# A change to a kernel

A Trainium2 kernel in Tile for eight cores. Each change is traced through the code before it is run; then its result is given, and at the end why.

## The inputs

From the reference program:

~~~python
kernel_name = 'mk_conv_preact_d2_conv_nhwc192_r2_d35baf'
~~~

The reference program's inputs, by name, type and shape, before any split over the cores:

~~~text
x: bfloat16 [2, 128, 128, 96]
L0_conv_w_qkv: bfloat16 [1, 1, 96, 288]
L0_conv_b_qkv: bfloat16 [288]
L0_conv_w_dw: bfloat16 [3, 3, 1, 288]
L0_conv_b_dw: bfloat16 [288]
L0_conv_temperature: bfloat16 [1, 4, 1, 1]
L0_conv_w_out: bfloat16 [1, 1, 96, 96]
L0_conv_b_out: bfloat16 [96]
~~~

## The kernel

This version passes the check below.

~~~python
import contextlib
import numpy as np
import concourse.bass as bass
from concourse import mybir
from concourse.libnrt import PhysicalAddress, get_dma_mask_from_physical, logical_to_physical_core_id
ET = mybir.EngineType
ALU = mybir.AluOpType
ACTF = mybir.ActivationFunctionType
AX = mybir.AxisListType
BF = mybir.dt.bfloat16
F16 = mybir.dt.float16
F32 = mybir.dt.float32
I32 = mybir.dt.int32
G8 = [list(range(8))]
MAGIC = 192.0
BIG = 1.0e30
def input_shard_spec():
    return {}
def _np_bf(a):
    import ml_dtypes
    return np.ascontiguousarray(a).astype(ml_dtypes.bfloat16)
def _consts():
    c = {}
    tab = np.zeros((8, 128, 8), np.float32)
    for r in range(8):
        tab[r, :, 0] = float(r % 4 != 0)
        tab[r, :, 1] = float(r % 4 != 3)
        tab[r, :, 2] = float(r >= 4)
        tab[r, :, 3] = -float(r % 4 == 0)
        tab[r, :, 4] = -float(r % 4 == 3)
        tab[r, :, 5] = -1.0
        tab[r, 0, 5] = -float(r % 4 == 0)
        tab[r, 33, 5] = -float(r % 4 == 3)
    c["tab"] = tab
    idf = np.eye(128, dtype=np.float32)
    ch = np.arange(96)
    g3 = (ch[:, None] // 3 == ch[None, :] // 3).astype(np.float32) / 49152.0
    hmask = np.where(ch[:, None] // 24 == ch[None, :] // 24, 0.0, -BIG).astype(np.float32)
    blk = np.zeros((128, 128), np.float32)
    for t in range(4):
        blk[32 * t:32 * t + 24, 32 * t:32 * t + 32] = 0.5
    big = np.full((128, 3, 24, 3), -BIG, np.float32)
    wgt = np.zeros((128, 3, 24, 3), np.float32)
    dlt = np.zeros((128, 24, 3), np.float32)
    sel = np.zeros((128, 4, 8, 3, 3), np.float32)
    for t in range(4):
        for a in range(24):
            h, ki = divmod(a, 3)
            p = 32 * t + a
            dlt[p, a, :] = 1.0
            sel[p, t, h, ki, :] = 1.0
            for kj in range(3):
                f = h * 9 + ki * 3 + kj
                for b in range(24):
                    h2, ki2 = divmod(b, 3)
                    for kj2 in range(3):
                        f2 = h2 * 9 + ki2 * 3 + kj2
                        wgt[p, 2 - kj, b, kj2] = (8 - f2 % 8) * 16384 + ((t * 8 + h2) * 3 + ki2) * 96 + kj2
                        if f // 8 == f2 // 8 and f != f2:
                            big[p, 2 - kj, b, kj2] = 0.0
    c["cf1"] = np.concatenate([idf, np.pad(g3, ((0, 32), (0, 0))), np.pad(hmask, ((0, 32), (0, 0)))], axis=1)
    c["cf"] = np.concatenate([
        blk, big.reshape(128, -1), wgt.reshape(128, -1), dlt.reshape(128, -1)], axis=1)
    cw = np.array([min(i, 2, 127 - i) + 1 for i in range(128)], np.float32)
    cc = np.array([min(i, 2, 95 - i) + 1 for i in range(96)], np.float32)
    sh = np.zeros((128, 3, 128), np.float32)
    for ki in range(3):
        for i in range(126):
            sh[i, ki, i + ki] = 1.0
            sh[126, ki, i + ki] = -MAGIC
    c["cb1"] = _np_bf(idf)
    c["cb"] = _np_bf(np.concatenate([sh.reshape(128, -1), sel.reshape(128, -1)], axis=1))
    c["cnt"] = np.ascontiguousarray(cw[:, None] * cc[None, :])
    hm = np.zeros((4, 96), np.float32)
    for i in range(96):
        hm[i // 24, i] = 1.0
    c["hm"] = hm
    c["one"] = _np_bf(np.ones((1, 72 * 94), np.float32))
    return c
def _runs(j):
    res = []
    f, end = 8 * j, 8 * j + 8
    while f < end:
        u, kj = divmod(f, 3)
        if kj == 0 and end - f >= 3:
            n = (end - f) // 3
            res.append((u, n, 0, 3, f - 8 * j))
            f += 3 * n
        else:
            n = min(3 - kj, end - f)
            res.append((u, 1, kj, n, f - 8 * j))
            f += n
    return res
def kernel(tc, ins, outs):
    nc = tc.nc
    C = _consts()
    cd = {k: nc.inline_tensor(v, name="cst_" + k) for k, v in C.items()}
    x = ins["x"].rearrange("b h w c -> (b h) w c")
    of = outs[0].rearrange("b h w c -> (b h) w c")
    w_qkv = ins["L0_conv_w_qkv"].rearrange("a b c o -> (a b c) o")
    b_qkv = ins["L0_conv_b_qkv"].rearrange("(a o) -> a o", a=1)
    w_dw = ins["L0_conv_w_dw"].rearrange("a b c o -> c (a b o)")
    b_dw = ins["L0_conv_b_dw"].rearrange("(a o) -> a o", a=1)
    temp = ins["L0_conv_temperature"].rearrange("a h b c -> h (a b c)")
    w_out = ins["L0_conv_w_out"].rearrange("a b c o -> (a b c) o")
    b_out = ins["L0_conv_b_out"].rearrange("(a o) -> a o", a=1)
    pid = nc.sync.partition_id()
    pida = nc.scalar.partition_id()
    pidv = nc.vector.partition_id()
    v = nc.vector
    act = nc.scalar
    pe = nc.tensor
    gp = nc.gpsimd
    with tc.sbuf_pool(name="sb", bufs=1) as P, tc.sbuf_pool(name="sb2", bufs=2) as P2, contextlib.ExitStack() as ctx:
        ph1 = contextlib.ExitStack()
        P1 = ph1.enter_context(tc.sbuf_pool(name="sb1", bufs=1))
        man = contextlib.ExitStack()
        man.enter_context(tc.manual_schedule(engines={ET.PE, ET.DVE, ET.Activation, ET.SP}))
        xs = P.tile([128, 35, 97], BF, name="xs")
        s1 = P1.tile([128, 34, 97], BF, name="s1")
        s2 = P1.tile([128, 34, 97], BF, name="s2")
        cb1 = P.tile([128, 128], BF, name="cb1")
        cf1 = P.tile([128, 320], F32, name="cf1")
        tabt = P.tile([128, 8], F32, name="tabt")
        v.memset(xs[:, :, 96:97], 1.0)
        for q in range(4):
            nc.sync.dma_start(out=xs[:, 1 + 8 * q:9 + 8 * q, 0:96],
                              in_=x[bass.ds(pid * 32 + 8 * q, 8), :, :].rearrange("h w c -> w h c"))
        act.dma_start(out=cb1[:], in_=cd["cb1"][:, :])
        act.dma_start(out=xs[:, 33:35, 0:96], in_=x[bass.ds((pida * 32 + 32) % 256, 2), :, :].rearrange("h w c -> w h c"))
        act.dma_start(out=tabt[:], in_=cd["tab"][bass.ds(pida, 1), :, :].rearrange("a p f -> (a p) f"))
        act.dma_start(out=xs[:, 0:1, 0:96], in_=x[bass.ds((pida * 32 + 255) % 256, 1), :, :].rearrange("h w c -> w h c"))
        wq = P.tile([97, 288], BF, name="wq")
        dwb = P1.tile([97, 9, 288], BF, name="dwb")
        mh = P.tile([128, 2], F32, name="mh")
        gp.memset(mh[:], -0.5)
        sb1 = P.tile([97, 2], F32, name="sb1")
        gp.memset(sb1[:], 1.0)
        onesb = P.tile([128, 128], BF, name="onesb")
        gp.memset(onesb[:], 1.0)
        xT = P1.tile([97, 36, 130], BF, name="xT")
        gp.memset(xT[:, 0:1, :], 0.0)
        gp.memset(xT[:, 35:36, :], 0.0)
        gp.memset(xT[:, :, 0:1], 0.0)
        gp.memset(xT[:, :, 129:130], 0.0)
        ones = P.tile([128, 128], F32, name="ones")
        gp.memset(ones[:], 1.0)
        x1b = P.tile([128, 32, 97], BF, name="x1b")
        gp.memset(x1b[:, :, 96:97], 1.0)
        gp.dma_start(out=cf1[:], in_=cd["cf1"][:, :])
        gp.dma_start(out=wq[0:96, :], in_=w_qkv)
        gp.dma_start(out=wq[96:97, :], in_=b_qkv)
        bdw = P.tile([97, 288], BF, name="bdw")
        gp.dma_start(out=bdw[96:97, :], in_=b_dw)
        mt = P.tile([97, 96], BF, name="mt")
        gp.dma_start(out=mt[96:97, :], in_=b_out)
        wo = P.tile([96, 96], BF, name="wo")
        gp.dma_start(out=wo[:], in_=w_out)
        tmp4 = P.tile([4, 1], BF, name="tmp4")
        gp.dma_start(out=tmp4[:], in_=temp)
        hm = P.tile([4, 96], F32, name="hm")
        gp.dma_start(out=hm[:], in_=cd["hm"][:, :])
        idb = cb1[:]
        idf = cf1[:, 0:128]
        g3 = cf1[0:96, 128:224]
        hmask = cf1[0:96, 224:320]
        tmf = P.tile([4, 1], F32, name="tmf")
        gp.tensor_copy(tmf[:], tmp4[:])
        vS = P1.tile([97, 32, 128], BF, name="vS")
        for q in range(4):
            lo, hi = 8 * q, (8 * q + 8 if q < 3 else 34)
            if q == 3:
                v.tensor_scalar(xs[:, 33:35, :], xs[:, 33:35, :], tabt[:, 1:2], None, ALU.mult)
                v.tensor_scalar(xs[:, 0:1, :], xs[:, 0:1, :], tabt[:, 0:1], None, ALU.mult)
            nc.sync.dma_start(out=s1[0:127, lo:hi, :], in_=xs[1:128, 1 + lo:1 + hi, :])
        for q in range(4):
            lo, hi = 8 * q, (8 * q + 8 if q < 3 else 34)
            nc.sync.dma_start(out=s2[0:126, lo:hi, :], in_=xs[2:128, 1 + lo:1 + hi, :])
        cb = P.tile([128, C["cb"].shape[1]], BF, name="cb")
        cnt = P.tile([128, 96], F32, name="cnt")
        cf = P.tile([128, C["cf"].shape[1]], F32, name="cf")
        idh = P.tile([128, 128], F16, name="idh")
        gp.tensor_copy(idh[:], cb1[:])
        o = 0
        sh = cb[:, o:o + 384].rearrange("p (a b) -> p a b", a=3); o += 384
        sel = cb[:, o:o + 288].rearrange("p (a b) -> p a b", b=3); o += 288
        o = 0
        blk = cf[:, o:o + 128]; o += 128
        bigm = cf[:, o:o + 216].rearrange("p (a b c) -> p a b c", a=3, b=24); o += 216
        wgt = cf[:, o:o + 216].rearrange("p (a b c) -> p a b c", a=3, b=24); o += 216
        dlt = cf[:, o:o + 72].rearrange("p (b c) -> p b c", b=24); o += 72
        W9 = P1.tile([97, 9, 288], BF, name="W9")
        Wp = P1.tile([97, 9, 288], BF, name="Wp")
        W9f = W9[:].rearrange("p a b -> p (a b)")
        Wpf = Wp[:].rearrange("p a b -> p (a b)")
        TX = [P1.tile([97, 16, 130], BF, name=f"TX{k}") for k in range(4)]
        us = P1.tile([97, 3, 96], F32, name="us")
        U1 = P1.tile([97, 3, 96], BF, name="U1")
        U2 = P1.tile([97, 3, 96], BF, name="U2")
        def rowtransform(k):
            a, b, op = ((1, 3, ALU.subtract), (2, 3, ALU.add), (3, 2, ALU.subtract), (2, 4, ALU.subtract))[k]
            v.tensor_tensor(TX[k][:], xT[:, a:a + 31:2, :], xT[:, b:b + 31:2, :], op)
        def wtransform():
            g = [Wp[:, 3 * k:3 * k + 3, 192:288] for k in range(3)]
            v.tensor_tensor(us[:], g[0], g[2], ALU.add)
            v.tensor_tensor(U1[:], us[:], g[1], ALU.add)
            v.tensor_tensor(U2[:], us[:], g[1], ALU.subtract)
        def stats_payload(ptile, name):
            pay = P.tile([96, 2], F32, name=name)
            junk = P.tile([96, 96], F32, name=name + "j")
            act.copy(pay[:, 0:1], ptile[0:96, 96:97])
            v.scalar_tensor_tensor(junk[:], ptile[0:96, 0:96], 1.0, idf[0:96, 0:96], ALU.mult, ALU.mult, accum_out=pay[:, 1:2])
            return pay
        def exchange(pay, n, name):
            gat = P.tile([96, 8, n], F32, name=name)
            with tc.collective(replica_groups=G8, shared_outs=[gat[:]], sems=1) as cc:
                inc = cc.remote_dma_broadcast_einops(gat[:], pay[:], remote_sem=cc.sems[0], repeat="R p f -> S p R f")
                cc.wait_inc(cc.sems[0], inc, acquire=[gat[:]])
            return gat
        def total(gat, n, name):
            tot = P.tile([96, n], F32, name=name + "t")
            v.tensor_reduce(tot[:], gat[:, bass.ds((pidv // 4) * 4, 4), :].rearrange("p r f -> p f r"), axis=AX.X, op=ALU.add)
            return tot
        def rstd_mean(ps, name, out):
            mv = P.tile([96, 2], F32, name=name + "mv")
            v.tensor_copy(mv[:], ps)
            msq = P.tile([96, 1], F32, name=name + "q")
            v.tensor_tensor(msq[:], mv[:, 0:1], mv[:, 0:1], ALU.mult)
            v.scalar_tensor_tensor(msq[:], mv[:, 1:2], 1e-5, msq[:], ALU.add, ALU.subtract)
            gp.tensor_tensor(out[:, 0:1], msq[:], mh[0:96, 0:1], ALU.pow)
            return mv
        HD = [(0, 0), (1, 0), (2, 0), (0, 1), (1, 1), (2, 1), (1, -1), (2, -1), (0, 2), (1, 2), (2, 2), (1, -2), (2, -2)]
        Ab = P1.tile([97, 13, 97], BF, name="Ab")
        with tc.psum_pool(name="ps_m", bufs=1) as PM:
            with tc.psum_pool(name="ps_a", bufs=1) as PA:
                st1 = PA.tile([97, 97], F32, name="st1")
                A0 = PA.tile([97, 2, 97], F32, name="A0")
                A1 = PA.tile([97, 3, 97], F32, name="A1")
                A2 = PA.tile([97, 3, 97], F32, name="A2")
                Am1 = PA.tile([97, 2, 97], F32, name="Am1")
                Am2 = PA.tile([97, 2, 97], F32, name="Am2")
                Dm = P.tile([97, 97], BF, name="Dm")
                nm_ = [0]
                def mtile():
                    nm_[0] += 1
                    return PM.tile([128, 512], F32, name=f"m{nm_[0] % 2}")
                def mA(which, h):
                    f, l = h == 0, h == 31
                    if which == 0:
                        pe.matmul(A0[:], xs[:, 1 + h, :], xs[:, 2 + h:4 + h, :], start=f, stop=l)
                    elif which == 1:
                        pe.matmul(A1[:], xs[0:127, 1 + h, :], s1[0:127, h:h + 3, :], start=f, stop=l)
                    elif which == 2:
                        pe.matmul(A2[:], xs[0:126, 1 + h, :], s2[0:126, h:h + 3, :], start=f, stop=l)
                    elif which == 3:
                        pe.matmul(Am1[:], s1[0:127, h, :], xs[0:127, 2 + h:4 + h, :], start=f, stop=l)
                    else:
                        pe.matmul(Am2[:], s2[0:126, h, :], xs[0:126, 2 + h:4 + h, :], start=f, stop=l)
                def tr(i):
                    n = 8 if i < 4 else 2
                    mb_ = mtile()[0:97, :].bitcast(BF).rearrange("p (a b) -> p a b", b=128)
                    for k in range(n):
                        src = 1 + 8 * i + k if i < 4 else (0, 33)[k]
                        pe.transpose(mb_[:, k, :], xs[:, src, :], idb)
                    if i == 4:
                        act.copy(xT[:, 1, 1:129], mb_[:, 0, :])
                        act.copy(xT[:, 34, 1:129], mb_[:, 1, :])
                    elif i % 2 == 0:
                        act.copy(xT[:, 2 + 8 * i:10 + 8 * i, 1:129], mb_)
                    else:
                        v.tensor_copy(xT[:, 2 + 8 * i:10 + 8 * i, 1:129], mb_)
                def wmul(i):
                    v.tensor_tensor(W9[:, 3 * i:3 * i + 3, :], dwb[:, 3 * i:3 * i + 3, :],
                                    wq[:].unsqueeze(1).broadcast_to([97, 3, 288]), ALU.mult)
                    if i == 1:
                        v.tensor_tensor(W9[96:97, 4, :], W9[96:97, 4, :], bdw[96:97, :], ALU.add)
                def gn1():
                    tot1 = total(gat1, 2, "gat1")
                    m = mtile()
                    pe.matmul(m[0:96, 0:2], g3, tot1[:], start=True, stop=True)
                    mv = rstd_mean(m[0:96, 0:2], "g1", sb1[0:96, :])
                    v.tensor_scalar(Dm[:], idf[0:97, 0:97], sb1[:, 0:1], None, ALU.mult)
                    v.scalar_tensor_tensor(Dm[0:96, 96:97], mv[:, 0:1], -1.0, sb1[0:96, 0:1], ALU.mult, ALU.mult)
                def wprime(i):
                    m = mtile()
                    pe.matmul(m[0:97, 0:432], Dm[:], W9f[:, 432 * i:432 * i + 432], start=True, stop=True)
                    if i % 2 == 0:
                        act.copy(Wpf[:, 432 * i:432 * i + 432], m[0:97, 0:432])
                    else:
                        v.tensor_copy(Wpf[:, 432 * i:432 * i + 432], m[0:97, 0:432])
                for q in range(4):
                    for h in range(8 * q, 8 * q + 8):
                        pe.matmul(st1[:], xs[:, 1 + h, :], xs[:, 1 + h, :], start=(h == 0), stop=(h == 31))
                    tr(q)
                    if q == 0:
                        act.dma_start(out=dwb[:].rearrange("p a b -> p (a b)"), in_=w_dw.broadcast_to([97, 2592]))
                pay1 = stats_payload(st1, "pay1")
                gat1 = exchange(pay1, 2, "gat1")
                act.activation(Ab[:, 0, :], st1[:], ACTF.Copy, scale=0.5)
                tr(4)
                for h in range(32):
                    mA(0, h)
                for i in range(3):
                    wmul(i)
                v.tensor_copy(Ab[:, 1:3, :], A0[:])
                rowtransform(1)
                rowtransform(2)
                for h in range(32):
                    if h == 26:
                        gn1()
                    mA(1, h)
                act.copy(Ab[:, 3:6, :], A1[:])
                for h in range(32):
                    if h >= 10 and h % 4 == 2:
                        wprime((h - 10) // 4)
                    mA(3, h)
                v.tensor_copy(Ab[:, 6:8, :], Am1[:])
                wtransform()
                rowtransform(0)
                act.dma_start(out=vS[96:97, :, :].rearrange("p a b -> p (a b)"), in_=cd["one"][:, 0:4096])
                act.dma_start(out=cb[:], in_=cd["cb"][:, :])
                act.dma_start(out=cnt[:], in_=cd["cnt"][:, :])
                act.dma_start(out=cf[:], in_=cd["cf"][:, :])
                for h in range(16):
                    mA(2, h)
                ph = [mtile() for i in range(2)]
                for k in range(3):
                    pe.matmul(ph[0][:, 0:192], xT[:, 2, k:k + 128], Wp[:, 6 + k, 0:192], start=(k == 0), stop=(k == 2))
                for k in range(3):
                    pe.matmul(ph[0][:, 192:384], xT[:, 33, k:k + 128], Wp[:, k, 0:192], start=(k == 0), stop=(k == 2))
                for k in range(3):
                    pe.matmul(ph[1][0:34, 0:192], xT[:, k:k + 34, 1], Wp[:, 3 * k + 2, 0:192], start=(k == 0), stop=(k == 2))
                for k in range(3):
                    pe.matmul(ph[1][0:34, 192:384], xT[:, k:k + 34, 128], Wp[:, 3 * k, 0:192], start=(k == 0), stop=(k == 2))
                nph = P1.tile([128, 4, 192], BF, name="nph")
                rph = P1.tile([128, 4, 288], BF, name="rph")
                grp = [(ph[0], 0, 128, 3), (ph[0], 192, 128, 4), (ph[1], 0, 34, 5), (ph[1], 192, 34, 5)]
                for i, (pt, co, n, tcol) in enumerate(grp):
                    v.tensor_scalar(nph[0:n, i, :], pt[0:n, co:co + 192], tabt[0:n, tcol:tcol + 1], None, ALU.mult)
                for i in range(2):
                    n = (128, 34)[i]
                    pv = ph[i][0:n, 0:384].rearrange("p (a b) -> p a b", b=192)
                    act.copy(rph[0:n, 2 * i:2 * i + 2, 0:96], pv[:, :, 0:96])
                    act.activation(rph[0:n, 2 * i:2 * i + 2, 96:288], pv, ACTF.Copy, scale=0.5)
                for h in range(16, 32):
                    mA(2, h)
                v.tensor_copy(Ab[:, 8:11, :], A2[:])
                rowtransform(3)
                for h in range(32):
                    mA(4, h)
                act.copy(Ab[:, 11:13, :], Am2[:])
            with tc.psum_pool(name="ps_y", bufs=1) as PY:
                Yp = [PY.tile([97, 2, 192], F32, name=f"yp{i}") for i in range(5)]
                gk = PY.tile([96, 288], F32, name="gk")
                Y = P1.tile([97, 9, 192], BF, name="Y")
                for t9 in range(9):
                    ty, tx = divmod(t9, 3)
                    use = [(i, (ty - dy) * 3 + tx - dx) for i, (dy, dx) in enumerate(HD)
                           if 0 <= ty - dy < 3 and 0 <= tx - dx < 3]
                    for n_, (i, tp) in enumerate(use):
                        pe.matmul(Yp[t9 // 2][:, t9 % 2, :], Ab[:, i, :], Wp[:, tp, 0:192], start=(n_ == 0), stop=(n_ == len(use) - 1))
                    if t9 % 2 == 1 or t9 == 8:
                        b_ = t9 // 2
                        w_ = 2 if t9 % 2 else 1
                        if b_ % 2 == 0:
                            act.copy(Y[:, 2 * b_:2 * b_ + w_, :], Yp[b_][:, 0:w_, :])
                        else:
                            v.tensor_copy(Y[:, 2 * b_:2 * b_ + w_, :], Yp[b_][:, 0:w_, :])
                for i, (pt, co, n, tcol) in enumerate(grp):
                    pe.matmul(gk[:, 0:192].rearrange("p (a b) -> p a b", b=96), nph[0:n, i, 96:192],
                              rph[0:n, i, :].rearrange("p (a b) -> p a b", b=96)[:, 0:3:2, :], start=(i == 0), stop=False)
                for t9 in range(9):
                    pe.matmul(gk[:, 0:192], Wp[:, t9, 96:192], Y[:, t9, :], start=False, stop=False)
                    pe.matmul(gk[:, 0:96], Y[:, t9, 96:192], Wp[:, t9, 0:96], start=False, stop=(t9 == 8))
                for i, (pt, co, n, tcol) in enumerate(grp):
                    pe.matmul(gk[:, 192:288], nph[0:n, i, 0:96], rph[0:n, i, 96:192], start=(i == 0), stop=False)
                for t9 in range(9):
                    pe.matmul(gk[:, 192:288], Wp[:, t9, 0:96], Y[:, t9, 0:96], start=False, stop=(t9 == 8))
                pay2 = P.tile([96, 98], F32, name="pay2")
                junk2 = P.tile([96, 96], F32, name="junk2")
                act.copy(pay2[:, 0:96], gk[:, 0:96])
                v.scalar_tensor_tensor(junk2[:], gk[:, 96:192], 1.0, idf[0:96, 0:96], ALU.mult, ALU.mult, accum_out=pay2[:, 96:97])
                v.scalar_tensor_tensor(junk2[:], gk[:, 192:288], 1.0, idf[0:96, 0:96], ALU.mult, ALU.mult, accum_out=pay2[:, 97:98])
        gat2 = exchange(pay2, 98, "gat2")
        x1 = P.tile([128, 32, 96], F32, name="x1")
        with tc.psum_pool(name="ps_d", bufs=1) as PD, tc.psum_pool(name="ps_v", bufs=1) as PV, tc.psum_pool(name="ps_o", bufs=2) as PO:
            defer = []
            def vunits():
                for g in range(4):
                    ts = {}
                    e = vS[0:96, 8 * g:8 * g + 8, :].rearrange("p (a b) c -> p b a c", b=2)
                    for k in (1, 2, 0, 3):
                        pv = PV.tile([128, 4, 128], F32, name=f"pv{k}")[0:96]
                        for kx in range(3):
                            w_ = (Wp[:, kx, 192:288], U1[:, kx, :], U2[:, kx, :], Wp[:, 6 + kx, 192:288])[k]
                            pe.matmul(pv, w_, TX[k][:, 4 * g:4 * g + 4, kx:kx + 128], start=(kx == 0), stop=(kx == 2))
                        ad = v if g == 0 or (g == 3 and k == 3) else gp
                        if k in (1, 2):
                            ts[k] = P2.tile([96, 4, 128], F32, name=f"ve{k}")
                            act.activation(ts[k][:], pv, ACTF.Copy, scale=0.5)
                        elif k == 0:
                            ts[0] = P2.tile([96, 4, 128], F32, name="ve0")
                            v.tensor_tensor(ts[0][:], ts[1][:], pv, ALU.add)
                            ad.tensor_tensor(e[:, 0], ts[0][:], ts[2][:], ALU.add)
                        else:
                            ts[3] = P2.tile([96, 4, 128], F32, name="ve3")
                            v.tensor_tensor(ts[3][:], ts[1][:], pv, ALU.subtract)
                            if g:
                                ad.tensor_tensor(e[:, 1], ts[3][:], ts[2][:], ALU.subtract)
                            else:
                                defer.append(lambda e=e, ts=ts: v.tensor_tensor(e[:, 1], ts[3][:], ts[2][:], ALU.subtract))
                        yield
            vu = vunits()
            def vnext(n):
                for i in range(n):
                    next(vu)
            st2 = PD.tile([96, 97], F32, name="st2")
            def oproj(b, e):
                if b < 4:
                    po = PO.tile([128, 4, 128], F32, name="po")[:, :, 0:96]
                else:
                    po = PV.tile([128, 4, 128], F32, name=f"pv{(1, 2, 0, 3)[b - 4]}")[:, :, 0:96]
                pe.matmul(po, idb, xs[:, 1 + 4 * b:5 + 4 * b, 0:96], start=True, stop=False)
                for i in range(4):
                    pe.matmul(po[:, i, :], vS[:, 4 * b + i, :], mt[:], start=False, stop=(i == 3))
                act.copy(x1b[:, 4 * b:4 * b + 4, 0:96], po)
                return lambda: (v.tensor_copy if e is v else act.copy)(x1[:, 4 * b:4 * b + 4, :], po)
            def ostat(b):
                for i in range(4):
                    r = 4 * b + i
                    pe.matmul(st2[:], x1b[:, r, 0:96], x1b[:, r, :], start=(r == 0), stop=(r == 31))
            tps = PD.tile([96, 96], F32, name="lp")
            pe.matmul(tps[:, 0:1], hm[:], tmf[:], start=True, stop=True)
            t96 = P.tile([96, 1], F32, name="t96")
            v.tensor_copy(t96[:], tps[:, 0:1])
            vnext(6)
            tot2 = total(gat2, 98, "gat2")
            rn = P.tile([96, 2], F32, name="rn")
            v.tensor_scalar(rn[:], tot2[:, 96:98], 2.0, 1e-24, ALU.mult, ALU.max)
            gp.tensor_tensor(rn[:], rn[:], mh[0:96, 0:2], ALU.pow)
            rqt = P.tile([96, 1], F32, name="rqt")
            v.tensor_tensor(rqt[:], rn[:, 1:2], t96[:], ALU.mult)
            dk = P.tile([96, 96], F32, name="dk")
            v.tensor_scalar(dk[:], idf[0:96, 0:96], rn[:, 0:1], None, ALU.mult)
            defer.pop()()
            vnext(3)
            lp = PD.tile([96, 96], F32, name="lp")
            pe.matmul(lp[:], tot2[:, 0:96], dk[:], start=True, stop=True)
            lg = P.tile([96, 96], F32, name="lg")
            v.scalar_tensor_tensor(lg[:], lp[:], rqt[:], hmask, ALU.mult, ALU.add)
            nm = P.tile([96, 1], F32, name="nm")
            v.tensor_reduce(nm[:], lg[:], axis=AX.X, op=ALU.max, negate=True)
            ex = P.tile([96, 96], F32, name="ex")
            ssum = P.tile([96, 1], F32, name="ssum")
            act.activation(ex[:], lg[:], ACTF.Exp, bias=nm[:], scale=1.0, accum_out=ssum[:])
            rs = P.tile([96, 1], F32, name="rs")
            v.reciprocal(rs[:], ssum[:])
            pr = P.tile([96, 96], BF, name="pr")
            v.tensor_scalar(pr[:], ex[:], rs[:], None, ALU.mult)
            vnext(3)
            mtp = PD.tile([96, 96], F32, name="lp")
            pe.matmul(mtp[:], pr[:], wo[:], start=True, stop=True)
            v.tensor_copy(mt[0:96, :], mtp[:])
            for b in range(4):
                vnext(1)
                oproj(b, act)()
            for b in range(2):
                ostat(b)
            late = [oproj(b, v) for b in range(4, 6)]
            for b in range(2, 4):
                ostat(b)
            late += [oproj(b, v) for b in range(6, 8)]
            for b in range(4, 8):
                ostat(b)
            for f in late:
                f()
            pay3 = stats_payload(st2, "pay3")
        ph1.close()
        gat3 = exchange(pay3, 2, "gat3")
        sqd = P.tile([96, 1], F32, name="sqd")
        act.activation(sqd[:], ssum[:], ACTF.Sqrt)
        tot3 = total(gat3, 2, "gat3")
        GS = P.tile([128, 4, 8, 3, 96], F16, name="GS")
        base = P.tile([128, 32, 96], BF, name="base")
        cntb = P.tile([128, 96], F32, name="cntb")
        gp.tensor_scalar(cntb[:], cnt[:], tabt[:, 2:3], None, ALU.mult)
        P6 = ctx.enter_context(tc.sbuf_pool(name="sb6", bufs=1))
        fl2 = [P6.tile([128, 72, 94], BF, name=f"fl{k}") for k in range(2)]
        for k in range(2):
            nc.sync.dma_start(out=fl2[k][126:127, :, :].rearrange("p a b -> p (a b)"), in_=cd["one"][:, :])
        GA = GS[:].rearrange("p t h k c -> p t (h k) c")
        c8 = P.tile([128, 36], F32, name="c8")
        offi = P.tile([1, 2, 20], I32, name="offi")
        PH = ctx.enter_context(tc.psum_pool(name="ps_h", bufs=1))
        bets = [PH.tile([128, 336], F32, name=f"bet{p}") for p in range(2)]
        rq_ = PH.tile([128, 2, 216], F32, name="rq")
        rqs = [rq_[:, p, :] for p in range(2)]
        for p in range(2):
            v.memset(bets[p][64 * p:64 * p + 64, :], 0.0)
        with tc.psum_pool(name="ps_f", bufs=1) as PF, tc.psum_pool(name="ps_g", bufs=3) as PG:
            mb = PF.tile([128, 2, 96], F32, name="mb")
            warm = PF.tile([96, 512], F32, name="warm")
            for k in range(2):
                tk = tot3[:, k:k + 1]
                pe.matmul(mb[:, k, :], bass.AP(tensor=tk.tensor, offset=tk.offset, ap=[list(tk.ap[0]), [0, 128]]), g3, start=True, stop=True)
            mbs = P.tile([128, 2, 96], F32, name="mbs")
            var = P.tile([128, 96], F32, name="var")
            act.activation(var[:], mb[:, 0, :], ACTF.Square)
            v.scalar_tensor_tensor(var[:], mb[:, 1, :], 1e-5, var[:], ALU.add, ALU.subtract)
            act.activation(var[:], var[:], ACTF.Sqrt)
            v.reciprocal(mbs[:, 1, :], var[:])
            v.tensor_tensor(mbs[:, 0, :], mb[:, 0, :], mbs[:, 1, :], ALU.mult)
            def gn2(e, t, h0, h1):
                n = h1 - h0
                gt = P2.tile([128, 8, 96], F32, name="gt" + "01"[e is gp])
                e.tensor_tensor(gt[:, 0:n, :], x1[:, 8 * t + h0:8 * t + h1, :], mbs[:, 1, :].unsqueeze(1).broadcast_to([128, n, 96]), ALU.mult)
                e.tensor_tensor(GS[:, t, h0:h1, 0, :], gt[:, 0:n, :], mbs[:, 0, :].unsqueeze(1).broadcast_to([128, n, 96]), ALU.subtract)
            def shift1(t):
                nc.sync.dma_start(out=GS[0:127, t, :, 1, :], in_=GS[1:128, t, :, 0, :])
            def warmup(n):
                for i in range(n):
                    pe.matmul(warm[:, 0:480], GS[:, 0, 0, 0, :], GS[:, 0, 0:5, 0, :], start=True, stop=True)
            def shift(t, ki, e, ks=(0, 1)):
                for k in ks:
                    pg = PG.tile([128, 4, 96], F32, name="pg")
                    pe.matmul(pg[0:126, :, :], idh[:, ki:ki + 126], GS[:, t, 4 * k:4 * k + 4, 0, :], start=True, stop=True)
                    (act.copy if e is act else v.tensor_copy)(GS[0:126, t, 4 * k:4 * k + 4, ki, :], pg[0:126, :, :])
            def gram(p, lo, hi):
                et = bets[p][:, 120:336].rearrange("p (a b c) -> p a b c", a=3, b=24)
                bt = bets[p][:, 0:120].rearrange("p (a b) -> p a b", b=5)
                if lo == 2:
                    for kj, c_, first, last in ((0, 0, 1, 0), (0, 1, 0, 1), (1, 1, 1, 0), (1, 94, 0, 1), (2, 94, 1, 0), (2, 95, 0, 1)):
                        for t in (2 * p, 2 * p + 1):
                            pe.matmul(et[32 * t:32 * t + 24, 2 - kj, :, :], GA[0:126, t, :, c_], GA[0:126, t, :, c_ - kj:c_ - kj + 3],
                                      start=bool(first), stop=bool(last), tile_position=(0, 32 * t))
                for c_ in range(lo, hi):
                    for t in (2 * p, 2 * p + 1):
                        pe.matmul(bt[32 * t:32 * t + 24, :, :], GA[0:126, t, :, c_], GA[0:126, t, :, c_ - 2:c_ + 3],
                                  start=(c_ == 2), stop=(c_ == 93), tile_position=(0, 32 * t))
            def argmin(p):
                lo, hi = 64 * p, 64 * p + 64
                q = slice(lo, hi)
                gm = P.tile([128, 3, 24, 3], F32, name=f"gm{p}")
                ets = P.tile([128, 216], F32, name=f"ets{p}")
                act.copy(ets[q], bets[p][q, 120:336])
                if p:
                    yield None
                b0 = bets[p][q, 0:120].rearrange("p (a b) -> p a b", b=5)[:, 0:24, 0:3]
                bs = bass.AP(tensor=b0.tensor, offset=b0.offset, ap=[list(b0.ap[0]), [1, 3], list(b0.ap[1]), [1, 3]])
                v.tensor_tensor(gm[q], bs, ets[q].rearrange("p (a b c) -> p a b c", a=3, b=24), ALU.add)
                dg = P.tile([128, 24, 3], F32, name=f"dg{p}")
                g0 = gm[q, 0, :, :]
                gd = bass.AP(tensor=g0.tensor, offset=g0.offset + 2 * 72, ap=[list(g0.ap[0]), [3, 24], [-71, 3]])
                v.tensor_tensor(dg[q], gd, dlt[q], ALU.mult)
                sq = rqs[p][q, 144:216]
                yield lambda: pe.matmul(sq, blk[q, lo:hi], dg[q].rearrange("p a b -> p (a b)"), start=True, stop=True)
                D = P.tile([128, 3, 72], F32, name=f"D{p}")
                v.tensor_tensor(D[q].rearrange("p a b -> p (a b)"), gm[q].rearrange("p a b c -> p (a b c)"),
                                bigm[q].rearrange("p a b c -> p (a b c)"), ALU.add)
                v.tensor_tensor(D[q], D[q], sq.unsqueeze(1).broadcast_to([64, 3, 72]), ALU.subtract)
                yield None
                mx = P.tile([128, 3], F32, name=f"mx{p}")
                v.tensor_reduce(mx[q], D[q], axis=AX.X, op=ALU.max)
                wgv = wgt.rearrange("p a b c -> p a (b c)")
                for k in range(3):
                    v.scalar_tensor_tensor(D[q, k, :], D[q, k, :], mx[q, k:k + 1], wgv[q, k, :], ALU.is_equal, ALU.mult)
                yield None
                nn = P.tile([128, 3], F32, name=f"nn{p}")
                v.tensor_reduce(nn[q], D[q], axis=AX.X, op=ALU.max)
                ns = P.tile([128, 48, 3], F32, name=f"ns{p}")
                n0 = nn[q]
                nr = bass.AP(tensor=n0.tensor, offset=n0.offset + 2, ap=[list(n0.ap[0]), [0, 48], [-1, 3]])
                v.tensor_tensor(ns[q], sel[q, 48 * p:48 * p + 48, :], nr, ALU.mult)
                rr = rqs[p][:, 0:144]
                yield lambda: pe.matmul(rr, ones[q], ns[q].rearrange("p a b -> p (a b)"), start=True, stop=True)
                rr = rr.rearrange("p (a b) -> p a b", b=8)
                um = P.tile([128, 18], F32, name=f"um{p}")
                v.tensor_reduce(um[:], rr, axis=AX.X, op=ALU.min)
                umi = P.tile([1, 18], I32, name=f"umi{p}")
                v.tensor_copy(umi[:], um[0:1, :])
                v.tensor_scalar(offi[0:1, p, 0:18], umi[:], 16383, None, ALU.bitwise_and)
                yield None
                ec = P.tile([128, 18, 8], F32, name=f"ec{p}")
                cp = c8[:, 18 * p:18 * p + 18]
                v.tensor_tensor(ec[:], rr, um[:].unsqueeze(2).broadcast_to([128, 18, 8]), ALU.is_equal)
                v.tensor_reduce(cp, ec[:], axis=AX.X, op=ALU.add)
                v.tensor_scalar(cp, cp, 0.125, None, ALU.mult)
                yield None
            gn2(gp, 1, 4, 8)
            gn2(v, 0, 0, 4)
            gn2(v, 0, 4, 8)
            gn2(v, 1, 0, 4)
            gn2(gp, 3, 4, 8)
            for i in range(1):
                pe.matmul(warm[:, 0:192], mbs[:, 0, :], mbs[:].rearrange("p a b -> p (a b)"), start=True, stop=True)
            for k in range(2):
                shift(0, 1, act, (k,))
                shift(0, 2, act, (k,))
            warmup(1)
            shift(1, 1, v)
            shift(1, 2, act, (0,))
            warmup(1)
            shift(1, 2, act, (1,))
            warmup(2)
            gn2(v, 2, 0, 8)
            gn2(v, 3, 0, 4)
            shift1(2)
            shift1(3)
            for t in range(4):
                bt_ = P2.tile([128, 8, 96], F32, name="bt_")
                gp.tensor_tensor(bt_[:], GS[:, t, :, 0, :], cntb[:].unsqueeze(1).broadcast_to([128, 8, 96]), ALU.mult)
                gp.tensor_tensor(base[:, 8 * t:8 * t + 8, :], bt_[:], x1[:, 8 * t:8 * t + 8, :], ALU.add)
            gram(0, 2, 94)
            am = argmin(0)
            f = next(am)
            shift(2, 2, act)
            shift(3, 2, act)
        lands = []
        chunks = []
        for t in range(4):
            for (h0, h1) in ([(0, 1), (1, 2), (2, 4), (4, 6), (6, 8)], [(0, 2), (2, 4), (4, 6), (6, 8)], [(0, 2), (2, 4), (4, 6), (6, 8)], [(0, 4), (4, 7), (7, 8)])[t]:
                chunks.append((t, h0, h1))
        lands = [nc.dram_tensor(f"land{n}", [8, h1 - h0, 128, 96], BF) for n, (t, h0, h1) in enumerate(chunks)]
        GF = GS[:].rearrange("p t h k c -> p (t h k c)")
        BIAS = MAGIC - 0.5
        mg = P.tile([128, 1], F32, name="mg")
        v.memset(mg[:], BIAS)
        with tc.sbuf_pool(name="sb5", bufs=8) as P5, \
                tc.sbuf_pool(name="sb4", bufs=8) as P4, tc.psum_pool(name="ps_z", bufs=3) as PZ, tc.psum_pool(name="ps_k", bufs=1) as PK:
            man.close()
            man.enter_context(tc.manual_schedule(engines={ET.PE, ET.DVE, ET.Activation, ET.SP, ET.Pool}))
            cc = ctx.enter_context(tc.collective(replica_groups=G8, shared_outs=[l_[:, :, :, :] for l_ in lands], sems=len(chunks)))
            fls = {}
            regs = {}
            ON_POOL = range(1, 36, 2)
            ON_DVE = ()
            wm = PK.tile([96, 512], F32, name="wm")
            def keep(n):
                for i in range(n):
                    pe.matmul(wm[:, 0:485], x1b[:, 0, 0:96], x1b[:, 0:5, :].rearrange("p a b -> p (a b)"), start=True, stop=True)
            def product(t, j):
                if j == 0:
                    fls[t] = fl2[t % 2]
                i = 9 * t + j
                p, ii = divmod(i, 18)
                if ii == 0:
                    _, regs[p] = nc.values_load_multi_w_load_instructions(
                        offi[0:1, p, 0:18], engines=(ET.DVE,), min_val=0, max_val=9216 - 94,
                        skip_runtime_bounds_check_because="each offset is one of the constants in wgt, all within the bounds")
                pr_ = P4.tile([128, 8, 94], F16, name="pr_")
                mu = GF[0:126, bass.ds(regs[p][ii], 94)]
                gu = GS[0:126, t, :, :, :].rearrange("p h k c -> p (h k) c")
                for (u, nu, kj, nkj, q) in _runs(j):
                    i0 = gu[:, u:u + nu, :]
                    oo = pr_[0:126, q:q + nu * nkj, :].rearrange("p (a b) c -> p a b c", a=nu)
                    if nu == 1:
                        ap0 = bass.AP(tensor=i0.tensor, offset=i0.offset + kj, ap=[list(i0.ap[0]), [1, nkj], [1, 94]])
                        v.tensor_tensor(oo[:, 0], ap0, mu.unsqueeze(1).broadcast_to([126, nkj, 94]), ALU.mult)
                    else:
                        ap0 = bass.AP(tensor=i0.tensor, offset=i0.offset + kj, ap=[list(i0.ap[0]), list(i0.ap[1]), [1, nkj], [1, 94]])
                        v.tensor_tensor(oo, ap0, mu.unsqueeze(1).unsqueeze(1).broadcast_to([126, nu, nkj, 94]), ALU.mult)
                if i == 0:
                    next(am0)
                dst = fls[t][0:126, 8 * j:8 * j + 8, :]
                if i in ON_POOL:
                    gp.tensor_scalar(dst, pr_[0:126, :, :], c8[0:126, i:i + 1], BIAS, ALU.mult, ALU.add)
                elif i in ON_DVE:
                    v.tensor_scalar(dst, pr_[0:126, :, :], c8[0:126, i:i + 1], BIAS, ALU.mult, ALU.add)
                else:
                    act.activation(dst, pr_[0:126, :, :], ACTF.Identity, bias=mg[0:126, :], scale=c8[0:126, i:i + 1])
                if i == 2:
                    next(am)
            def fold(n):
                t, h0, h1 = chunks[n]
                nh = h1 - h0
                flk = fls[t][:].rearrange("p (h k) c -> p h k c", k=9)
                pz = PZ.tile([128, 4, 96], F32, name="pz")
                pe.matmul(pz[:, 0:nh, :].rearrange("p a b -> p (a b)"), idb, base[:, 8 * t + h0:8 * t + h1, :].rearrange("p a b -> p (a b)"), start=True, stop=False)
                for k in range(9):
                    ki, kj = divmod(k, 3)
                    pe.matmul(pz[:, 0:nh, kj:kj + 94], sh[0:127, ki, :], flk[0:127, h0:h1, k, :], start=False, stop=(k == 8))
                return pz
            def send(n, pz):
                t, h0, h1 = chunks[n]
                nh = h1 - h0
                res = P5.tile([128, 4, 96], BF, name="res")
                act.copy(res[:, 0:nh, :], pz[:, 0:nh, :])
                for arm in tc.SwitchCoreId([ET.Pool, ET.SP], n=256):
                    r = arm.logical % 8
                    b0 = arm.logical - r
                    tp = logical_to_physical_core_id(b0, arm.node_id_4)
                    pa = PhysicalAddress.from_phys(tp, node_id=arm.node_id_4)
                    masks = [get_dma_mask_from_physical(logical_to_physical_core_id(b0 + k, arm.node_id_4), tp) for k in range(8)]
                    if r:
                        dst, src = lands[n][r].rearrange("h w c -> w h c"), res[:, 0:nh, :]
                        cc.remote_dma(dst, src, remote_sem=cc.sems[n],
                                      pid=pa.pnc, routing_id=pa.rid, dma_engine_mask=masks[r])
                    else:
                        cc.wait_entry_barrier(synchronizes=[lands[n][:, :, :, :]])
                        nc.sync.dma_start(out=of[8 * t + h0:8 * t + h1].rearrange("h w c -> w h c"), in_=res[:, 0:nh, :])
                        cc.wait_inc(cc.sems[n], sum(bin(m).count("1") for m in masks[1:]), acquire=[lands[n][:, :, :, :]])
                        ov_ = of.rearrange("(k t h) w c -> t k h (w c)", t=4, h=8)
                        nc.sync.dma_start(out=ov_[t, 1:8, h0:h1], in_=lands[n][1:8].rearrange("k h w c -> k h (w c)"))
            f()
            next(am)
            next(am)
            f = next(am)
            gram(1, 2, 26)
            f()
            next(am)
            gram(1, 26, 94)
            am0, am = am, argmin(1)
            pend = []
            nxt = 0
            for i in range(36):
                t, j = divmod(i, 9)
                product(t, j)
                for q in range((8, 10, 11, 13, 15, 17).count(i)):
                    f = next(am)
                    if f:
                        f()
                if pend and pend[0][0] <= i:
                    send(*pend.pop(0)[1:])
                while nxt < len(chunks) and 8 * (i - 9 * chunks[nxt][0]) + 8 >= 9 * chunks[nxt][2]:
                    pend.append((i + (2, 2, 3, 2, 2, 2, 2, 2, 2, 3, 3, 3, 3, 4)[min(nxt, 13)], nxt, fold(nxt)))
                    keep({0: 1, 1: 1, 2: 2, 3: 1, 4: 3, 5: 1}.get(nxt, 0))
                    nxt += 1
            for p_ in pend:
                send(*p_[1:])
            man.close()
~~~

## The check

Each version is built for the chip and then run in the instruction-level simulator with its race detector on. The run must end, and the outputs must be finite and agree with the reference within bounds. A version can fail by a data race, a semaphore race, a deadlock, NaN or inf, wrong values, a read of memory that it has not written, or a refusal by the build. The simulator fills memory that was never written with NaN and refuses most reads of bytes that still belong to an earlier tile. Tile gives a tile its slot at its first write; tiles of one tag take their slots in the order in which the code first writes them, while other ready work may be reordered; a deadlock over slots is found when the kernel is built. The race detector takes semaphore waits and drains, with what follows from them, as order. Queue order serves between TensorE's matmuls and transposes, except in the row-tile case below; on another engine it does not order a compute instruction's write after an earlier compute instruction's read, whatever the distance. It also counts as data races, when nothing orders them, two engines on one PSUM bank and 32-partition quadrant, reads included; two matmuls from different row tiles of one tiling mode into one bank and quadrant; and two Pool instructions in which different Q7 cores both read or both write the same 16 partitions, the cores being counted from each operand's start partition. A wait on an engine's compute instruction covers its earlier compute instructions. Most reads of SBUF or PSUM bytes last written under another tensor's name are refused, padding included.

## Change 1, to the kernel above

~~~diff
--- before.py
+++ after.py
@@ -574,14 +574,25 @@
                 rr = rqs[p][:, 0:144]
                 yield lambda: pe.matmul(rr, ones[q], ns[q].rearrange("p a b -> p (a b)"), start=True, stop=True)
                 rr = rr.rearrange("p (a b) -> p a b", b=8)
+                if p == 0:
+                    rrs = P.tile([128, 18, 8], F32, name="rrs")
+                    act.copy(rrs[:], rr)
                 um = P.tile([128, 18], F32, name=f"um{p}")
                 v.tensor_reduce(um[:], rr, axis=AX.X, op=ALU.min)
                 umi = P.tile([1, 18], I32, name=f"umi{p}")
                 v.tensor_copy(umi[:], um[0:1, :])
                 v.tensor_scalar(offi[0:1, p, 0:18], umi[:], 16383, None, ALU.bitwise_and)
-                yield None
                 ec = P.tile([128, 18, 8], F32, name=f"ec{p}")
                 cp = c8[:, 18 * p:18 * p + 18]
+                if p == 0:
+                    gp.tensor_tensor(ec[:], rrs[:], um[:].unsqueeze(2).broadcast_to([128, 18, 8]), ALU.is_equal)
+                    gp.tensor_tensor(ec[:, :, 0:4], ec[:, :, 0:4], ec[:, :, 4:8], ALU.add)
+                    gp.tensor_tensor(ec[:, :, 0:2], ec[:, :, 0:2], ec[:, :, 2:4], ALU.add)
+                    gp.tensor_tensor(cp, ec[:, :, 0], ec[:, :, 1], ALU.add)
+                    gp.tensor_scalar(cp, cp, 0.125, None, ALU.mult)
+                    yield None
+                    return
+                yield None
                 v.tensor_tensor(ec[:], rr, um[:].unsqueeze(2).broadcast_to([128, 18, 8]), ALU.is_equal)
                 v.tensor_reduce(cp, ec[:], axis=AX.X, op=ALU.add)
                 v.tensor_scalar(cp, cp, 0.125, None, ALU.mult)
@@ -659,17 +670,20 @@
                     else:
                         ap0 = bass.AP(tensor=i0.tensor, offset=i0.offset + kj, ap=[list(i0.ap[0]), list(i0.ap[1]), [1, nkj], [1, 94]])
                         v.tensor_tensor(oo, ap0, mu.unsqueeze(1).unsqueeze(1).broadcast_to([126, nu, nkj, 94]), ALU.mult)
-                if i == 0:
-                    next(am0)
                 dst = fls[t][0:126, 8 * j:8 * j + 8, :]
-                if i in ON_POOL:
+                if i < 2:
+                    for k0, k1, e in (((0, 5, act), (5, 8, gp)), ((0, 1, gp), (1, 8, gp)))[i]:
+                        dst = fls[t][0:126, 8 * j + k0:8 * j + k1, :]
+                        if e is act:
+                            act.activation(dst, pr_[0:126, k0:k1, :], ACTF.Identity, bias=mg[0:126, :], scale=c8[0:126, i:i + 1])
+                        else:
+                            gp.tensor_scalar(dst, pr_[0:126, k0:k1, :], c8[0:126, i:i + 1], BIAS, ALU.mult, ALU.add)
+                elif i in ON_POOL:
                     gp.tensor_scalar(dst, pr_[0:126, :, :], c8[0:126, i:i + 1], BIAS, ALU.mult, ALU.add)
                 elif i in ON_DVE:
                     v.tensor_scalar(dst, pr_[0:126, :, :], c8[0:126, i:i + 1], BIAS, ALU.mult, ALU.add)
                 else:
                     act.activation(dst, pr_[0:126, :, :], ACTF.Identity, bias=mg[0:126, :], scale=c8[0:126, i:i + 1])
-                if i == 2:
-                    next(am)
             def fold(n):
                 t, h0, h1 = chunks[n]
                 nh = h1 - h0
@@ -708,8 +722,8 @@
             gram(1, 2, 26)
             f()
             next(am)
-            gram(1, 26, 94)
-            am0, am = am, argmin(1)
+            gram(1, 26, 72)
+            am = argmin(1)
             pend = []
             nxt = 0
             for i in range(36):
@@ -721,9 +735,17 @@
                         f()
                 if pend and pend[0][0] <= i:
                     send(*pend.pop(0)[1:])
+                if i == 2:
+                    next(am)
                 while nxt < len(chunks) and 8 * (i - 9 * chunks[nxt][0]) + 8 >= 9 * chunks[nxt][2]:
+                    if nxt == 0:
+                        pend.append((i + 1, 0, fold(0)))
+                        gram(1, 72, 94)
+                        keep(1)
+                        nxt += 1
+                        continue
                     pend.append((i + (2, 2, 3, 2, 2, 2, 2, 2, 2, 3, 3, 3, 3, 4)[min(nxt, 13)], nxt, fold(nxt)))
-                    keep({0: 1, 1: 1, 2: 2, 3: 1, 4: 3, 5: 1}.get(nxt, 0))
+                    keep({1: 1, 2: 2, 3: 1, 4: 3, 5: 1}.get(nxt, 0))
                     nxt += 1
             for p_ in pend:
                 send(*p_[1:])
~~~

### Trace

1. The hunks, in order.
 - `argmin`, p == 0: new tile `rrs` ([128,18,8] F32, pool `P`, 576 bytes), filled by `act.copy(rrs[:], rr)` from PSUM tile `rq`. The equality count moves from DVE to five Pool instructions on `ec` and `c8[:, 0:18]`, followed by one yield and a return. For p == 1 the yield only moves below two Python lines.
 - `product`: `next(am0)` and `next(am)` leave. The affine steps for i = 0 and 1 are split by rows of `fls[0]` between ACT and Pool.
 - Before the loop: `gram(1, 26, 72)` replaces `gram(1, 26, 94)`, and `am0` goes.
 - In the loop: `next(am)` at i == 2 after the send; `gram(1, 72, 94)` after `fold(0)`; chunk 0 is sent at i + 1.

2. Do the generator steps still match the calls? For p = 0 the yields are: sq lambda, None, None, rr lambda, None. The calls are `f = next(am)` after `gram(0, 2, 94)`, then `next(am)`, `next(am)`, `f = next(am)`, and after `f()` one `next(am)`. That makes five calls for five yields. The fifth emits `rrs`, `um`, `offi` and the whole Pool chain, and nothing resumes the generator again. For p = 1 the yields are None, sq, None, None, rr, None, None: seven. The calls are i = 2, then 8, 10, 11, 13, 15, 17: also seven. The second `offi` half appears at i = 15 and `c8[:, 18:36]` at 17, both before `product(2, 0)` at i = 18. The lambdas returned at 8 and 13 are run by `if f: f()`. This closes.

3. Is `rr` complete, and may ACT read it beside DVE? `pe.matmul(rr, ones[q], ...)` has 128 stationary columns, so all 128 partitions of 144 columns are written. `f()` precedes the `next(am)` that emits the copy. ACT may read PSUM, and the copy's output is SBUF. `act.copy(rrs[:], rr)` and `v.tensor_reduce(um[:], rr, ...)` read one bank in all quadrants, and the Trainium skill's PSUM page says that ScalarE and VectorE reads there at once collide. Both go through the one tile `rq_`, however, and Tile serializes a same-bank pair of two engines within a tensor. The reduce therefore waits for the copy. The next writer of that bank, sq of p = 1 at i = 8, is the same tile and follows both. No unordered pair remains.

4. Are the Pool operands legal and written? `rrs`, `um`, `ec` and `c8` are all SBUF, so Pool never touches PSUM; the copy exists for that reason. `um` [128,18] is broadcast to [128,18,8], matching `ec`. `rrs` and `um` are fully written beforehand by ACT and DVE under those names. Comparison by `is_equal` on Pool is the one op that Pool has not run earlier in this code; the Trainium skill names no limit on it, and nothing printed refuses it.

5. Does the folding sum come out right? With 8 flags, `ec[0:4] += ec[4:8]`, then `ec[0:2] += ec[2:4]`, then cp = ec[0] + ec[1]. Each in-place output overlaps its first input element for element, and its second input is disjoint. The total is the count that `tensor_reduce` gave. Times 0.125 is unchanged. Equality needs the copy to be exact: `rr` holds integers below 8·16384 + 9216 = 140288, well inside fp32, and an fp32-to-fp32 copy leaves them alone.

6. Could the Pool chain read stale bytes between its instructions? The Trainium skill's GPSIMD page warns that a Pool instruction reading what a different core wrote needs a wait. Every operand here starts at partition 0, over 128 partitions in the chain and 126 in the affine steps, so core k stays on partitions 16k to 16k+15. Tile also tracks the RAW on `ec` and `cp` and emits waits. ACT's read `scale=c8[0:126, 0:1]` at i = 0 is a cross-engine RAW on a tracked tile. The old DVE write of that half is gone, so there is no second writer.

7. The split affine steps. At i = 0, rows 0–4 go to ACT and rows 5–7 to Pool; at i = 1, row 8 goes to Pool, then rows 9–15. Together these are rows 0 to 15 with no overlap and no gap, with `pr_` slices [0:5], [5:8], [0:1], [1:8] to match. `fold(0)` uses h = 0, k = 0..8, which is rows 0 to 8. All are emitted by i = 1. Row 126 of `fl2[0]` is filled by the earlier DMA. This holds.

8. When is `fold(0)` reached? The test 8i + 8 >= 9 fails at i = 0 (8) and passes at i = 1 (16). Chunk 1 needs 18, so it fails at i = 1 and passes at i = 2 (24). At i = 1, then, PE runs `fold(0)`, `gram(1, 72, 94)`, `keep(1)`. At i = 2 come product(2), send(0), `next(am)`, fold(1). The ets copy `act.copy(ets[q], bets[p][q, 120:336])` is thus emitted after the last gram, and the DVE read of `bt` comes later still at i = 8.

9. Does splitting the open group of `bt` break accumulation? `start=(c_ == 2)` is in `gram(1, 2, 26)`, `stop=(c_ == 93)` in the last piece; 26..71 and 72..93 cover the rest once each. `lo == 2` holds only for the first piece, so `et` is not repeated. The matmuls now interleaved write `pz`, which is another tile and so another bank; two live tiles never share one. No start flag clears `bets[1]`'s bits in between. The rr matmul of p = 0, between the first two pieces, is in `rq`. Sums are intact.

10. Can the new PE order lock? `gram(1, 72, 94)` sits behind `fold(0)`, which waits for the affine steps, which wait for `c8[:, 0:18]`, Pool's chain, `rrs` and rr. Those need only PE work before `gram(1, 26, 72)`. ACT's order is the rrs copy, i = 0, i = 2, send(0)'s res copy, ets; res waits for `fold(0)` and ets for the gram right after it, with no wait back on ACT. product(2) on DVE and ACT needs neither.

11. The earlier send. At i = 2 `pend` holds only chunk 0 with key 2, so it is popped; chunk 1 has key 4. Pool has emitted its i = 0 and 1 work before the switch, and every core follows the same order. Core 0 waits on `sems[0]` for the others' sends, and those depend on their own `fold(0)`, not on core 0's later work. The semaphores and counts are untouched. `pz` with 3 slots is released earlier than before, and `pr_` keeps its 8 slots.

12. Space: `rrs` adds 576 bytes to `P`. The largest phase is roughly 70 KiB of `P`, 34 of `P2` and 75 of `P1`, well below 208 KiB. PSUM pools are unchanged: 3 + 3 + 1 banks.

13. Weighing. No fault was found. The riskiest new access is ACT's read of `rr` beside DVE's reduce in the same bank; it closes because `rqs[p]` is a slice of the single tile `rq_`, where Tile orders two engines. What remains is the acceptance of `is_equal` on Pool and unseen details of the builder. The forecast is that the version passes.

Verdict before the run: it passes the check (chance of passing: 88 in 100).

### Result

The version was refused by the build.

~~~text
AssertionError: tensor_tensor on nc.gpsimd: is_equal with in0 dt.float32, in1 dt.float32 and out dt.float32 has no Pool-engine datapath: with a floating-point out the Pool engine runs only pow, or add, subtract and mult on floating-point inputs (neuron-cc: NCC_IBIR766 "the Pool engine only supports pow/add/subtract/mult for float TensorTensor", or NCC_IXCG966 / NCC_IXCG083 when in0 is a 32- or 64-bit integer); use nc.vector.tensor_tensor
~~~

## Trying a fix

The message refuses a Pool `tensor_tensor` with `is_equal`, float32 inputs and float32 output: with a floating-point output Pool runs only pow, or add, subtract and mult on floating-point inputs. The only such line is `gp.tensor_tensor(ec[:], rrs[:], um[:]...is_equal)`, which the change added; `rrs`, `um` and `ec` are all F32. Step 4 of the trace let it through. The next three Pool instructions are float adds and the last is a `tensor_scalar` of the kind the kernel already runs, so none repeats the slip. A repair can supply the same flags from an engine that can compare, and leave the count on Pool. DVE ran this comparison before and the message names it. Reading `rrs` keeps the copy in use, and the flags still go to `ec` for the Pool adds.

~~~diff
--- before.py
+++ after.py
@@ -586,5 +586,5 @@
                 cp = c8[:, 18 * p:18 * p + 18]
                 if p == 0:
-                    gp.tensor_tensor(ec[:], rrs[:], um[:].unsqueeze(2).broadcast_to([128, 18, 8]), ALU.is_equal)
+                    v.tensor_tensor(ec[:], rrs[:], um[:].unsqueeze(2).broadcast_to([128, 18, 8]), ALU.is_equal)
                     gp.tensor_tensor(ec[:, :, 0:4], ec[:, :, 0:4], ec[:, :, 4:8], ALU.add)
                     gp.tensor_tensor(ec[:, :, 0:2], ec[:, :, 0:2], ec[:, :, 2:4], ALU.add)
~~~

DVE accepts the comparison, and `rrs` holds exact integers, so the flags are unchanged. The new edges run ACT copy, DVE flags, Pool adds, then the affine steps on ACT and Pool; no earlier instruction waits on a later one, so no cycle forms. No tile or byte is added. The remaining risk is a fault that the build stop hid, in the split affine steps, the divided gram or the earlier send; their counts and order hold, so passing is likely. Chance of passing: 87 in 100.

The patched version passed the check.

The run confirms that the build takes the comparison on DVE and that the version passes the check; the patched version was not run on a chip. The patch cures the fault and keeps the folding adds on Pool. It gives up the comparison's move off DVE. No Pool instruction reads `rrs` any more, so the ACT copy is no longer needed to spare Pool a PSUM read. No other place needs mending.

## Why change 1 failed

The rule is the builder's, stated in its message: an elementwise two-tensor instruction on Pool with a floating-point output may only raise to a power or, on floating-point inputs, add, subtract or multiply. A comparison is outside that list, and keeping its operands in SBUF did not bring it inside. Before the change the p == 0 flags were made on DVE, as those of p == 1 still are, so no Pool instruction broke the rule.

On a chip. The build refuses this version, so no program exists and nothing reaches a chip.

The trace in hindsight. Step 4 went wrong. It singled out `is_equal` as the one op that Pool had not run earlier, then closed on "nothing printed refuses it". Absence of a rule was taken as permission. The code gave a warning: every `gp.tensor_tensor` in the passing kernel uses `pow`, `mult`, `subtract` or `add`, and every `ALU.is_equal` there is issued on `v`, on DVE. Step 13 named the same doubt and still forecast a pass, which the verdict put at 88 in 100.

Step 5 is right that the three-stage fold equals the old reduce, and the patched version, which keeps that fold, passed. That says nothing about whether the instruction that makes the flags can be built on Pool.

To carry over. When an elementwise instruction moves from VectorE to Pool, check its ALU op together with the dtypes: a Pool `tensor_tensor` with a floating-point out takes only pow, or add, subtract and mult on floating-point inputs. A comparison can stay on VectorE while the additions that follow it move.
